# Mamba block, 4-bit feed-forward, attention and latent-expert layers over two batches

A Trainium2 kernel in Tile, and a series of changes to it. Each change is traced through the code, then its result is given.

The kernel runs a selective-scan block and then feed-forward, attention and latent-expert layers on two batches of 512 rows. The scan phase walks 128 steps, one for each of 16 batch-channel pairs and 8 groups of two states. In it VectorE forms the `bx` product in `times_B` and runs `scan`, ScalarE forms the decay exponentials, GpSimd multiplies by C, and TensorE sums the states into the PSUM tile `y` through identity matmuls. The `stream` generator and jobs spawned on a tick counter place projections, dequantisation and gating between the scan steps, with two PSUM banks handed out by `turns`. `pin()` holds the engines in `ORDERED` to the order of tracing, and the tracked reads and writes of each tile supply the waits across engines.

## The inputs

The reference program's inputs, by name, type and shape:

~~~text
L0_attn_hidden_states: float32 [2, 512, 512]
L0_attn_W_in: float32 [2048, 512]
L0_attn_conv_w: float32 [1024, 4]
L0_attn_conv_b: float32 [1024]
L0_attn_W_x: float32 [64, 1024]
L0_attn_W_dt: float32 [1024, 32]
L0_attn_b_dt: float32 [1024]
L0_attn_A_log: float32 [1024, 16]
L0_attn_D: float32 [1024]
L0_attn_W_out: float32 [512, 1024]
L0_ffn_gate_qweight: int32 [64, 1376]
L0_ffn_gate_scales: float16 [4, 1376]
L0_ffn_gate_zeros: int32 [4, 172]
L0_ffn_up_qweight: int32 [64, 1376]
L0_ffn_up_scales: float16 [4, 1376]
L0_ffn_up_zeros: int32 [4, 172]
L0_ffn_down_qweight: int32 [172, 512]
L0_ffn_down_scales: float16 [11, 512]
L0_ffn_down_zeros: int32 [11, 64]
L1_attn_Wq: float32 [512, 16, 32]
L1_attn_bq: float32 [16, 32]
L1_attn_Wk: float32 [512, 16, 1]
L1_attn_bk: float32 [16, 1]
L1_attn_Wv: float32 [512, 16, 1]
L1_attn_bv: float32 [16, 1]
L1_ffn_gate_w: float32 [512, 8]
L1_ffn_up_w: float32 [512, 1024]
L1_ffn_down_w: float32 [1024, 512]
L1_ffn_fc1_w: float32 [512, 256]
L1_ffn_fc2_w: float32 [256, 512]
L1_ffn_expert_w: float32 [256, 256]
L1_ffn_ln_gamma: float32 [512]
L1_ffn_ln_beta: float32 [512]
~~~

## The kernel

This version passes the check below. Parts that the changes do not touch are left out, as marked.

~~~python
from contextlib import ExitStack
import concourse.bass as bass
import concourse.tile as tile
from concourse import mybir
from concourse.bass import ts
from concourse.masks import make_identity
from concourse._compat import with_exitstack
F32 = mybir.dt.float32
F16 = mybir.dt.float16
I32 = mybir.dt.int32
AF = mybir.ActivationFunctionType
ALU = mybir.AluOpType
AX = mybir.AxisListType
PSUM = bass.MemoryType.PSUM
DRAM = bass.MemoryType.DRAM
P = 128
B = 2
S = 512
H = 512
NT = B * S // P
TB = S // P
KH = H // P
D_IN = 1024
NCH = D_IN // P
N_ST = 16
R_DT = 32
R_B, R_C = 32, 48
N_ROW = R_C + N_ST
KCONV = 4
NG = 2
NGI = N_ST // NG
INTER = 1376
PACK = 8
IC = [min(P, INTER - i * P) for i in range((INTER + P - 1) // P)]
HD = 16
NH = 32
INT, LAT, NE = 1024, 256, 8
PW = 2 * P
NP = (INTER + PW - 1) // PW
CUTS = [(0, 2), (2, 4), (4, NP)]
# ... lines 41 to 46 left out
):
    nc = tc.nc
    def pool(scope, name, bufs=1, space=None):
        kw = {"space": space} if space is not None else {"reuse_waits": "tile"}
        return scope.enter_context(tc.tile_pool(name=name, bufs=bufs, **kw))
    const = pool(ctx, "const")
# ... lines 53 to 57 left out
    for t in range(NT):
        xt = xpool.tile([P, H], F32, tag=f"x{t}", name=f"x{t}")
        x.append(xt)
    def load_x(b):
        for t in range(b * TB, (b + 1) * TB):
            (nc.scalar if t % 2 and not b else nc.sync).dma_start(out=x[t], in_=x_in[ts(t, P), :])
    load_x(0)
    ident = const.tile([P, P], F32, name="ident")
    make_identity(nc, ident)
    mhalf = const.tile([P, TB], F32, name="mhalf")
    nc.gpsimd.memset(mhalf, -0.5)
    half = const.tile([P, TB], F32, name="half")
    nc.gpsimd.memset(half, 0.5)
    mhalf3 = const.tile([P, TB, 3], F32, name="mhalf3")
    nc.gpsimd.memset(mhalf3, -0.5)
    NCP = KCONV + 2 + N_ST
    ch = const.tile([P, NCH, NCP], F32, name="ch")
    nc.gpsimd.dma_start(out=ch, in_=chan)
    wdt = const.tile([R_DT + 1, D_IN], F32, name="wdt")
    nc.gpsimd.dma_start(out=wdt, in_=W_dt)
    A = const.tile([P, NCH, N_ST], F32, name="A")
    w48 = const.tile([P, KH, 3 * HD], F32, name="w48")
    b48 = const.tile([P, 3 * HD], F32, name="b48")
    wgt = const.tile([P, KH, NE], F32, name="wgt")
    def w4(src, name, chunks=KH, cols=PW):
        t_ = wst.tile([P, KH, PW], F32, tag="w4", name=name)
        nc.sync.dma_start(out=t_[:, :chunks, :cols], in_=src)
        return t_
    def moments(srcs, name):
        mv = stat.tile([P, TB, 2], F32, tag="mv", name=f"mv_{name}")
        for i, s in enumerate(srcs):
            st = stat.tile([P, 6], F32, tag="st", name=f"st_{name}_{i}")
            nc.vector.bn_stats(st, s)
            nc.vector.bn_aggr(mv[:, i, :], st)
        return mv
    def rstd(mv, name, n=TB):
        ve = stat.tile([P, TB], F32, tag="ve", name=f"ve_{name}")
        nc.vector.tensor_scalar(ve[:, :n], mv[:, :n, 1], 1e-5, None, ALU.add)
        rs = stat.tile([P, TB], F32, tag="rs", name=f"rs_{name}")
        nc.gpsimd.tensor_tensor(rs[:, :n], ve[:, :n], mhalf[:, :n], ALU.pow)
        return rs
    def minus_mean(mv, rs, name, n=TB, beside_scan=False):
        if beside_scan:
            nm = stat.tile([P, TB], F32, tag="nm", name=f"nm_{name}")
# ... lines 102 to 107 left out
        nm = stat.tile([P, TB], F32, tag="nm", name=f"nm_{name}")
# ... lines 109 to 112 left out
    def scale_bias(mv, name, n=TB):
        rs = rstd(mv, name, n)
        return rs, minus_mean(mv, rs, name, n)
    def apply(dst, src, rs, nm, i):
        nc.scalar.activation(
            dst, src, AF.Identity, bias=nm[:, i : i + 1], scale=rs[:, i : i + 1]
        )
    def xs(b):
        return x[b * TB : (b + 1) * TB]
    def norm_tiles(b, idx, dst, bank, xnew, name, interleaved=False):
        n = len(idx)
        rs, nm = scale_bias(moments([xs(b)[i] for i in idx], name), name, n)
# ... lines 125 to 135 left out
    def normed_T(b, dst, bank, xnew, name, **kw):
        norm_tiles(b, range(TB), dst, bank, xnew, name, **kw)
    scans, now = [], [0]
    pool_at = [-9]
    def pool_turn():
        while pool_at[0] == (now[0] - 1) // 2:
            yield 1
        pool_at[0] = (now[0] - 1) // 2
    wgu_d = dram.tile([P, 2, KH, INTER], F32, tag="wgu", name="wgu_d")
    wd_d = dram.tile([INTER, H], F32, tag="wd", name="wd_d")
    wfe_d = dram.tile([P, KH, LAT], F32, tag="wfe", name="wfe_d")
    def zeros(dz, zrs, ng, n, name):
        nw, m = n // PACK, ng * len(zrs)
        zw = dz.tile([P, nw], I32, tag="zw", name=f"zw_{name}")
        for i, zr in enumerate(zrs):
            nc.sync.dma_start(out=zw[i * ng : (i + 1) * ng], in_=zr)
        zi = dz.tile([P, nw, PACK], I32, tag="zi", name=f"zi_{name}")
# ... lines 153 to 156 left out
        zf = dz.tile([P, n], F16, tag="zf", name=f"zf_{name}")
        nc.vector.tensor_scalar(zf[:m], zi[:m].rearrange("p w e -> p (w e)"), 1.0, None, ALU.add)
        zd = dram.tile([m, n], F16, tag=f"zd_{name}", name=f"zd_{name}")
        nc.sync.dma_start(out=zd, in_=zf[:m])
        return [zd[i * ng : (i + 1) * ng] for i in range(len(zrs))]
    RG = P // PACK
    CW = CUTS[0][1] * PW
    def word_loads(parts, n0, n1, qw, z, s, step, eng, engz):
        def at(p0, m):
            return slice(p0, p0 + step * (m - 1) + 1, step)
        n = n1 - n0
        for p0, src, r0, r1, sc, zd in parts:
            eng.dma_start(out=qw[at(p0, r1 - r0), :n], in_=src[r0:r1, n0:n1])
        for rows_, dst, en in ((4, s, eng), (5, z, engz)):
            for part in parts:
                p0, r0, r1, rows = part[0], part[2], part[3], part[rows_]
                g0, g1 = r0 // RG, r1 // RG
                for ga, gb, m in ((g0, g1, RG), (g1, g1 + 1, r1 - g1 * RG)):
                    if m:
                        q0 = p0 + step * (ga * RG - r0)
                        en.dma_start(
                            out=dst[at(q0, (gb - ga) * m), :n],
                            in_=rows[ga:gb, n0:n1].unsqueeze(1).to_broadcast([gb - ga, m, n]),
                        )
    def nibble(q, qw, j):
        nc.vector.tensor_scalar(q, qw, 4 * j, 15, ALU.logical_shift_right, ALU.bitwise_and)
    class GateUpWords:
        def parts(self, zds):
            hp_ = KH * RG
            return [(0, gate_q, 0, hp_, gate_s, zds[0]), (1, up_q, 0, hp_, up_s, zds[1])]
        def cut(self, a, tiles, zds, eng, engz):
            n0, n1 = CUTS[a][0] * PW, min(CUTS[a][1] * PW, INTER)
            qw, z, s, q, w = tiles
            word_loads(self.parts(zds), n0, n1, qw, z, s, 2, eng, engz)
            return [(n0, n1, qw, z, s, q, w, j) for j in range(PACK)]
        def start(self, dq, zds):
            def tl(dt, tag, bufs):
                return lambda name: dq.tile([P, CW], dt, tag=tag, name=f"{tag}_{name}", bufs=bufs)
            self.todo = []
            for a in range(2):
                nm = f"gu{a}"
                self.todo += self.cut(
                    a,
                    (tl(I32, "qw", 2)(nm), tl(F16, "z", 2)(nm), tl(F16, "s", 2)(nm),
                     tl(I32, "q", 3), tl(F32, "w", 4)),
                    zds, nc.gpsimd, nc.sync,
                )
        def last(self, tile_of, zds):
            assert not self.todo
            zs = tile_of(F16, 1, "zs_gu2", 2 * S)
            self.todo = self.cut(
                2,
                (tile_of(I32, 0, "qw_gu2"), zs[:, :S], zs[:, S:],
                 lambda n: tile_of(I32, 2 + int(n[-1]) % 2, f"q_{n}"),
                 lambda n: tile_of(F32, 4 + int(n[-1]) % 4, f"w_{n}")),
                zds, nc.sync, nc.sync,
            )
        def steps(self):
            n0, n1, qw, z, s, q_, w_, j = self.todo.pop(0)
            n, nm = n1 - n0, f"gu{n0}_{j}"
            q = q_(nm)
            beside = bool(scans)
            while beside and (now[0] % 2 == 0 or pool_at[0] == (now[0] - 1) // 2 - 1):
                yield 1
            nibble(q[:, :n], qw[:, :n], j)
            yield 2
            w = w_(nm)
            if beside:
                nc.scalar.copy(w[:, :n], q[:, :n])
                yield 2
                yield from pool_turn()
                nc.gpsimd.tensor_sub(w[:, :n], w[:, :n], z[:, :n])
                yield 1
                yield from pool_turn()
            else:
                nc.vector.tensor_sub(w[:, :n], q[:, :n], z[:, :n])
                yield 2
            nc.gpsimd.tensor_mul(w[:, :n], w[:, :n], s[:, :n])
            if beside:
                yield 2
            hp_ = KH * RG
            rows = slice(j % 2 * hp_, (j % 2 + 1) * hp_)
            (nc.sync if beside else nc.gpsimd).dma_start(
                out=wgu_d[rows, :, j // 2, n0:n1].rearrange("r a n -> (r a) n"), in_=w[:, :n]
            )
            yield 2
        def word(self):
            for _ in self.steps():
                pass
    def once(dq):
        def tl(dt, tag, name, bufs=1):
            return dq.tile([P, CW], dt, tag=tag, name=name, bufs=bufs)
        def words(parts, n, name):
            qw, z, s = tl(I32, "qw", f"qw_{name}"), tl(F16, "z", f"z_{name}"), tl(F16, "s", f"s_{name}")
            word_loads(parts, 0, n, qw, z, s, 1, nc.sync, nc.sync)
            r = sum(part[3] - part[2] for part in parts)
            for j in range(PACK):
                q = tl(I32, "q", f"q_{name}_{j}", 2)
                nibble(q[:r, :n], qw[:r, :n], j)
                w = tl(F32, "w", f"w_{name}_{j}", 3)
                nc.vector.tensor_sub(w[:r, :n], q[:r, :n], z[:r, :n])
                nc.gpsimd.tensor_mul(w[:r, :n], w[:r, :n], s[:r, :n])
                yield j, w
        zdd = zeros(dq, [down_z], len(IC), H, "d")[0]
        nr = INTER // PACK
        wd_v = wd_d.rearrange("(r e) n -> e r n", e=PACK)
        for j, w in words([(0, down_q, 0, P, down_s, zdd)], H, "d0"):
            nc.sync.dma_start(out=wd_v[j, :P, :], in_=w[:, :H])
            yield
# ... lines 266 to 270 left out
        for j, w in words(parts, hw, "d1"):
            for a in range(2):
                nc.sync.dma_start(out=wd_v[j, P:nr, ts(a, hw)], in_=w[a * m : (a + 1) * m, :hw])
            yield
        nc.sync.dma_start(out=w48[:, :, HD : 2 * HD], in_=Wk.rearrange("(k p) d -> p k d", p=P))
        nc.sync.dma_start(out=w48[:, :, 2 * HD :], in_=Wv.rearrange("(k p) d -> p k d", p=P))
        nc.sync.dma_start(out=b48[:, HD : 2 * HD], in_=bk.partition_broadcast(P))
        nc.sync.dma_start(out=b48[:, 2 * HD :], in_=bv.partition_broadcast(P))
        nc.sync.dma_start(out=wgt, in_=gate_w.rearrange("(k p) e -> p k e", p=P))
        wqs = [(w48[:, k, 0:HD], Wq[ts(k, P)]) for k in range(KH)]
        wqs.append((b48[:, 0:HD], bq.partition_broadcast(P)))
        for i, (dst, src) in enumerate(wqs):
            wq = tl(F32, "w", f"wq{i}", 3)[:, : HD * NH].rearrange("p (d h) -> p d h", h=NH)
            nc.sync.dma_start(out=wq, in_=src)
            nc.vector.tensor_reduce(dst, wq, AX.X, ALU.add)
            yield
    hTs, o16 = {}, {}
    def gu_weights(b, j):
        cols = slice(j * PW, min((j + 1) * PW, INTER))
        n = cols.stop - cols.start
        return [w4(wgu_d[:, a, :, cols], f"w{nm}{b}_{j}", KH, n) for a, nm in enumerate("gu")]
    def gu_proj(ps, w, e, m, hT):
        for kc in range(KH):
            nc.tensor.matmul(
                ps[:m], w[:, kc, e * P : e * P + m], hT[:, kc, :],
                start=(kc == 0), stop=(kc == KH - 1),
            )
        return ps
    def gptq_norm(b):
        mv = moments(o16[b], f"fo{b}")
        mv16 = stat.tile([P, TB, 2], F16, tag="mv16", name=f"mv16_{b}")
        nc.vector.tensor_copy(mv16, mv)
        ve = stat.tile([P, TB], F16, tag="ve16", name=f"ve16_{b}")
        nc.vector.tensor_scalar(ve, mv16[:, :, 1], 1.0013580322265625e-05, None, ALU.add)
        sd16 = stat.tile([P, TB], F16, tag="sd16", name=f"sd16_{b}")
        nc.gpsimd.tensor_tensor(sd16, ve, half, ALU.pow)
        rs = stat.tile([P, TB], F32, tag="rs", name=f"rs16_{b}")
        nc.vector.reciprocal(rs, sd16)
# ... lines 309 to 313 left out
    def xT_tile(name):
        return xTp.tile([P, KH, S], F32, tag="xT", name=name)
    ORDERED = (
# ... lines 317 to 319 left out
    def pin():
        seen = nc.cur_bb.bb.instructions
        for ins in seen[behind.get("n", 0) :]:
            if ins.engine not in ORDERED:
                continue
            prev = behind.get(ins.engine)
            if prev is not None:
                tc.add_manual_dep(
                    ins, prev.name,
                    mybir.DependencyInfo(mybir.DependencyClass.NoSync, mybir.DependencyReason.DATA),
                    reason="order of tracing",
                )
            behind[ins.engine] = ins
        behind["n"] = len(seen)
    def unpinned():
        behind.clear()
        behind["n"] = len(nc.cur_bb.bb.instructions)
    with ExitStack() as mamba:
        up_ = pool(mamba, "mu", 11)
        g0p = pool(mamba, "mg0", NCH)
        smp = pool(mamba, "msm")
        bcp = pool(mamba, "bc")
        jp = pool(mamba, "jp", 3)
        dtp = pool(mamba, "dtp", 2)
        dgp = pool(mamba, "dgp", 2)
        ps_m = pool(mamba, "pm", 2, PSUM)
        def new_u(name):
            return up_.tile([P, S], F32, tag="u", name=name)
        def new_g0(name):
            return g0p.tile([P, S], F32, tag="g0", name=name)
        def jrow(name):
            return jp.tile([P, S], F32, tag="j", name=name)
        def trow(name):
            return jp.tile([P, S], F32, tag="t", name=name, bufs=2)
        def mbank(name):
            return ps_m.tile([P, S], F32, tag="m", name=name)
        u = [[None] * NCH for _ in range(B)]
        g = [[None] * NCH for _ in range(B)]
        dtT, scr, xT = [], [], []
        for b in range(B):
            t_ = smp.tile([R_DT + 1, S], F32, tag=f"dtT{b}", name=f"dtT{b}")
            nc.gpsimd.memset(t_[R_DT : R_DT + 1, :], 1.0)
            dtT.append(t_)
        wx = smp.tile([P, NCH, N_ROW], F32, name="wx")
        nc.gpsimd.dma_start(out=wx, in_=W_x)
        Bbs = [[None] * NGI for _ in range(B)]
        Cbs = [[None] * NGI for _ in range(B)]
        st = {}
        def w_in(part, b, c):
            key = "w", part, b, c // 2
            if key not in st:
                st[key] = w4(W_in[part * NCH // 2 + c // 2], f"w_{'xg'[part]}{b}_{c // 2}")
            return st[key]
        def evict_x(c, ps, uc):
            nc.scalar.activation(
                uc, ps, AF.Identity,
                bias=ch[:, c, KCONV : KCONV + 1], scale=ch[:, c, KCONV - 1 : KCONV],
            )
        def conv(c, ps, uc):
            for s in range(1, KCONV):
                nc.vector.scalar_tensor_tensor(
                    uc[:, s:], ps[:, : S - s], ch[:, c, KCONV - 1 - s : KCONV - s],
                    uc[:, s:], ALU.mult, ALU.add,
                )
        def diag(k):
            c = k % NCH
            t_ = dgp.tile([P, P], F32, tag="dg", name=f"dg{k}")
            nc.scalar.activation(t_, ident, AF.Copy, scale=ch[:, c, KCONV + 1 : KCONV + 2])
            st["diag", k] = t_
        def ranks_of(b, c, i, ps):
            nc.tensor.matmul(
                ps[:, i, :], u[b][c][:, ts(i, P)], wx[:, c, :],
                start=(c == 0), stop=(c == NCH - 1),
            )
        def ranks_norm(b, ps):
            sq = jrow(f"sq{b}")[:, : TB * N_ROW].rearrange("p (i r n) -> p i r n", i=TB, n=N_ST)
            nc.scalar.activation(sq.rearrange("p i r n -> p i (r n)"), ps, AF.Square)
            yield 2
            ss = stat.tile([P, TB, 3], F32, tag="ss", name=f"ss{b}")
            nc.vector.tensor_reduce(
                ss[:, :, 0], sq[:, :, : R_DT // N_ST].rearrange("p i r n -> p i (r n)"), AX.X, ALU.add
            )
            nc.vector.tensor_reduce(ss[:, :, 1:], sq[:, :, R_DT // N_ST :], AX.X, ALU.add)
            r = stat.tile([P, TB, 3], F32, tag="rr", name=f"rr{b}")
            nc.vector.tensor_scalar(r[:, :, 0], ss[:, :, 0], 1.0 / R_DT, 1e-6, ALU.mult, ALU.add)
            nc.vector.tensor_scalar(r[:, :, 1:], ss[:, :, 1:], 1.0 / N_ST, 1e-6, ALU.mult, ALU.add)
            yield 1
            nc.gpsimd.tensor_tensor(r, r, mhalf3, ALU.pow)
            yield 3
            nb = jrow(f"nb{b}")[:, : TB * N_ROW].rearrange("p (i r) -> p i r", i=TB)
            eng = nc.gpsimd if b else nc.vector
            eng.tensor_mul(
                nb[:, :, :R_DT], ps[:, :, :R_DT], r[:, :, 0:1].to_broadcast([P, TB, R_DT])
            )
            eng.tensor_mul(
                nb[:, :, R_DT:].rearrange("p i (r n) -> p i r n", n=N_ST),
                ps[:, :, R_DT:].rearrange("p i (r n) -> p i r n", n=N_ST),
                r[:, :, 1:3].unsqueeze(3).to_broadcast([P, TB, 2, N_ST]),
            )
            st["nb", b] = nb
        def ranks_rows(b, pt):
            for i in range(TB):
                nc.tensor.transpose(pt[:N_ROW, ts(i, P)], st["nb", b][:, i, :], ident)
            return pt
        def ranks_out(b, pt):
            bc = jrow(f"bc{b}")
            nc.vector.tensor_copy(bc[R_B:N_ROW], pt[R_B:N_ROW])
            sc = dram.tile([N_ROW - R_B, S], F32, tag=f"scr{b}", name=f"scr{b}")
            nc.sync.dma_start(out=sc, in_=bc[R_B:N_ROW])
            scr.append(sc)
            nc.scalar.copy(dtT[b][:R_DT, :], pt[:R_DT])
        def states(b, gi):
            for lst, lo, nm in ((Bbs[b], 0, "B"), (Cbs[b], R_C - R_B, "C")):
                t_ = bcp.tile([P, NG, S], F32, tag=f"{nm}{gi}", name=f"{nm}{b}_{gi}")
                n0 = lo + gi * NG
                ins = nc.sync.dma_start(
                    out=t_, in_=scr[b][n0 : n0 + NG, :].partition_broadcast(P)
                )
                lst[gi] = t_
            return ins
        def dt_in(b, c):
            ps = mbank(f"pv{b}_{c}")
            nc.tensor.matmul(ps, wdt[:, ts(c, P)], dtT[b], start=True, stop=True)
            return ps
        def dt_out(b, c, ps):
            dt = dtp.tile([P, S], F32, tag="dt", name=f"dt{b}_{c}")
            nc.scalar.activation(dt, ps, AF.Softplus)
            st["dt", b, c] = dt
        gw = GateUpWords()
        with ExitStack() as p1:
            dq = pool(p1, "dq", 1)
            dz = pool(p1, "dz", 1)
            ps_1 = pool(p1, "p1mm", 2, PSUM)
            ps_r = pool(p1, "p1r", 1, PSUM)
            def bank1(i, name):
                return mbank(name) if i % 2 else ps_1.tile([P, S], F32, tag="mm", name=name)
            xT.append(xT_tile("xT0"))
            mvs, rn, xns, tps = {}, {}, {}, {}
            for i in range(TB + 2):
# ... lines 459 to 462 left out
                if 0 <= i - 1 < TB:
# ... lines 464 to 469 left out
                    for kc in range(KH):
                        nc.tensor.transpose(tp[:, kc, :], xn[:, ts(kc, P)], ident)
                if 0 <= i - 2 < TB:
                    nc.scalar.copy(xT[0][:, :, ts(i - 2, P)], tps[i - 2])
            nc.scalar.activation(A, ch[:, :, KCONV + 2 :], AF.Exp)
            zds = zeros(dz, [gate_z, up_z], KH, INTER, "gu")
            gw.start(dq, zds)
            nc.vector.tensor_scalar(A, A, -1.0, None, ALU.mult)
            diag(0)
            pr = ps_r.tile([P, TB, S], F32, tag="psm", name="psm0")[:, :, :N_ROW]
            for c in range(NCH):
                w = w_in(0, 0, c)
                ps = bank1(c, f"px0_{c}")
                for k in range(KH):
                    nc.tensor.matmul(
                        ps, w[:, k, ts(c % 2, P)], xT[0][:, k, :], start=(k == 0), stop=(k == KH - 1)
                    )
                    if k == 1 and c >= 2:
                        for i in range(TB):
                            ranks_of(0, c - 2, i, pr)
                uc = u[0][c] = new_u(f"u0_{c}")
                evict_x(c, ps, uc)
                early = [gw.steps() for _ in range(3 if c == 0 else 0)]
                for word in early:
                    next(word)
# ... lines 495 to 504 left out
            for _ in range(2):
                next(late)
            for c in (NCH - 2, NCH - 1):
                for i in range(TB):
                    ranks_of(0, c, i, pr)
            pg = mbank("pg0_0")
            for k in range(KH):
                nc.tensor.matmul(
                    pg, w_in(1, 0, 0)[:, k, 0:P], xT[0][:, k, :], start=(k == 0), stop=(k == KH - 1)
                )
# ... lines 515 to 522 left out
            ranks_out(0, ranks_rows(0, mbank("pt0")))
            for gi in range(NGI):
                last = states(0, gi)
            dt_out(0, 0, dt_in(0, 0))
            with tc.issue_after(last.ins):
                load_x(1)
            pin()
        g1p = pool(mamba, "mg1", 1)
        def g1_tile(dt, i, name, cols=S):
            return g1p.tile([P, cols], dt, tag=f"g1{i}", name=name)
        with ExitStack() as p2:
            bxp = pool(p2, "bx", 6)
            ps_y = pool(p2, "p2y", 1, PSUM)
            ps_du = pool(p2, "p2du", 1, PSUM)
            ps_da1 = pool(p2, "p2da1", 1, PSUM)
            ps_da0 = pool(p2, "p2da0", 1, PSUM)
            das = []
            for i, ps_da in enumerate((ps_da0, ps_da1)):
                da = ps_da.tile([P, NG, S], F32, tag=f"da{i}", name=f"da{i}")
                nc.vector.memset(da[:, :, 0:1], 0.0)
                das.append(da)
            jobs = []
            scans.append(1)
            def spawn(gen, lag=0):
                jobs.append([now[0] + lag, gen])
            def tick():
                now[0] += 1
                for job in list(jobs):
                    if job[0] <= now[0]:
                        try:
                            job[0] = now[0] + next(job[1])
                        except StopIteration:
                            jobs.remove(job)
            def silu_of(dst, src, th, rows=P):
                nc.scalar.activation(th[:rows], src[:rows], AF.Tanh, scale=0.5)
                nc.scalar.mul(dst[:rows], src[:rows], 0.5)
                nc.scalar.activation(th[:rows], th[:rows], AF.Identity, bias=1.0)
                yield 2
                yield from pool_turn()
                nc.gpsimd.tensor_mul(dst[:rows], th[:rows], dst[:rows])
            turns = []
            def bank_free():
                return len(turns) < 2 or turns[-2][1] is not None
            def release(name):
                next(t for t in turns if t[0] == name)[1] = now[0]
            def bank(name):
                while not bank_free():
                    yield None
                turns.append([name, None])
                return mbank(name)
            MM = 0.86
            STEP = 3.5
            def in_proj(b, ps, w, e):
                for k in range(KH):
                    nc.tensor.matmul(
                        ps, w[:, k, ts(e, P)], xT[b][:, k, :], start=(k == 0), stop=(k == KH - 1)
                    )
                    yield MM
            def gate_job(b, c, ps):
                gc = g[b][c] = new_g0(f"g0_{c}") if b == 0 else g1_tile(F32, c, f"g1_{c}")
                release(f"pg{b}_{c}")
                yield from silu_of(gc, ps, trow(f"th{b}_{c}"))
            def gate(b, c):
                w = w_in(1, b, c)
                if c + 2 - c % 2 < NCH:
                    w_in(1, b, c + 2 - c % 2)
                ps = yield from bank(f"pg{b}_{c}")
                yield from in_proj(b, ps, w, c % 2)
                spawn(gate_job(b, c, ps), 2)
# ... lines 592 to 605 left out
            def proj_x(c):
                w = w_in(0, 1, c)
                if c + 2 - c % 2 < NCH:
                    w_in(0, 1, c + 2 - c % 2)
                while now[0] < 2 * (NGI * (c - 3) + 4):
                    yield None
                ps = yield from bank(f"px1_{c}")
                yield from in_proj(1, ps, w, c % 2)
                spawn(x_job(c, ps), 2)
            def until(key, lag):
                while st.get(key, 1 << 30) + lag > now[0]:
                    yield None
            def norm_job(b, name):
                mv = stat.tile([P, TB, 2], F32, tag="mv", name=f"mv_{name}")
                for i, src in enumerate(xs(b)):
                    s6 = stat.tile([P, 6], F32, tag="st", name=f"st_{name}_{i}")
# ... lines 622 to 643 left out
                    def out(i=i, tp=tp):
                        nc.scalar.copy(dst[:, :, ts(i, P)], tp)
                        release(f"tp_{name}_{i}")
                        st[name, i, "free"] = st[name, "out"] = now[0]
                        yield 1
# ... lines 649 to 653 left out
            def ranks1_job(pm):
                sb = jrow("pr1")[:, : TB * N_ROW].rearrange("p (i r) -> p i r", i=TB)
                nc.scalar.copy(sb, pm)
                release("psm1")
                yield 2
                yield from ranks_norm(1, sb)
                st["nb1"] = now[0]
            def ranks1():
                yield from until(("u1", NCH - 1), 3)
                pm = yield from bank("psm1")
                pm = pm[:, : TB * N_ROW].rearrange("p (i r) -> p i r", i=TB)
                for i in range(TB):
                    for c in range(NCH):
                        ranks_of(1, c, i, pm)
                        if c % 4 == 3:
                            yield MM
                spawn(ranks1_job(pm), 2)
            def rows1():
                yield from until("nb1", 1)
                pt = yield from bank("pt1")
                ranks_rows(1, pt)
                def out():
                    ranks_out(1, pt)
                    release("pt1")
                    st["rows1"] = now[0]
                    yield 1
                spawn(out(), 2)
                yield MM / 2
            def norm_one(b, i, name):
                mv = moments([xs(b)[i]], f"{name}_{i}")
                rs = rstd(mv, f"{name}_{i}", 1)
                nm = minus_mean(mv, rs, f"{name}_{i}", 1, True)
                yield 4
                xn = jrow(f"xn_{name}_{i}")
                apply(
                    xn.rearrange("p (k a r) -> p r k a", k=KH, a=2),
                    xs(b)[i].rearrange("p (r k a) -> p r k a", k=KH, a=2), rs, nm, 0,
                )
                st[name, i] = now[0]
                st[name, i, "xn"] = xn
            def add_normed(b, i, src, o):
                name = f"mo{b}_{i}"
                mv = moments([src], name)
                yield 1
                rs = rstd(mv, name, 1)
                nm = minus_mean(mv, rs, name, 1, True)
                yield 4
                apply(o, src, rs, nm, 0)
                yield 2
                nc.gpsimd.tensor_add(xs(b)[i], xs(b)[i], o)
                yield 1
            w_out = W_outT.rearrange("(j k p) h -> j p k h", p=P, k=2)
            def wo_pair(b, i, j):
                w = wst.tile([P, 2, H], F32, tag="w4", name=f"wo{b}_{i}_{j}")
                nc.sync.dma_start(out=w, in_=w_out[j])
                return w
            def out_job(i, ps):
                o = jrow(f"o0_{i}")
                if i < TB - 1:
                    nc.scalar.copy(o, ps)
                    release(f"po0_{i}")
                    yield 3
                    yield from add_normed(0, i, o, o)
                else:
                    yield from add_normed(0, i, ps, o)
                    release(f"po0_{i}")
                yield 1
                yield from norm_one(0, i, "f0")
# ... lines 722 to 734 left out
                    def out(a=a, ps=ps):
                        t_ = trow(f"fe{a}")
                        nc.scalar.copy(t_, ps)
                        release(f"pfe{a}")
                        nc.sync.dma_start(
                            out=wfe_d[:, 2 * a : 2 * a + 2, :].rearrange("p k n -> p (k n)"), in_=t_
                        )
                        yield 1
# ... lines 743 to 763 left out
            def ffn_gate_job(i, ps):
                it = its[i] = (new_g0 if i < NCH else new_u)(f"it0_{i}")
                release(f"fg0_{i}")
                yield from silu_of(it, ps, trow(f"ti0_{i}"), IC[i])
                st["it", i] = now[0]
            def ffn_up_job(i, ps):
                while ("it", i) not in st or now[0] < st["it", i] + 2:
                    yield 1
                nc.vector.tensor_mul(its[i][: IC[i]], its[i][: IC[i]], ps[: IC[i]])
                release(f"fu0_{i}")
# ... lines 774 to 789 left out
            def stream():
# ... lines 791 to 794 left out
                yield from turned("n1", xT[1])
                for c in range(NCH):
                    yield from proj_x(c)
                yield from until("words", 2)
# ... lines 799 to 803 left out
                yield from rows1()
                for c in range(NCH - 4, NCH):
                    yield from gate(1, c)
                yield from fc1_expert()
# ... lines 808 to 811 left out
            def words_job():
                with tc.issue_after(last.ins):
                    gw.last(g1_tile, zds)
                yield 8
                running = []
                for _ in range(len(gw.todo)):
                    yield 6
                    running.append(gw.steps())
                    spawn(running[-1])
                while any(word.gi_frame is not None for word in running):
                    yield 1
                st["words"] = now[0]
            order = [(b, c) for b in range(B) for c in range(NCH)]
            NS = len(order) * NGI
            bxs = {}
            def exps(s):
                k, gi = divmod(s, NGI)
                b, c = order[k]
                for i in range(NG):
                    n = gi * NG + i
                    nc.scalar.activation(
                        das[s % 2][:, i, 1:], st["dt", b, c][:, 1:], AF.Exp, scale=A[:, c, n : n + 1]
                    )
            def new_du(k):
                b, c = order[k]
                du = st["du"] = ps_du.tile([P, S], F32, tag="du", name=f"du{b}_{c}")
                nc.scalar.copy(du, st["dt", b, c])
            def times_B(s):
                k, gi = divmod(s, NGI)
                b, c = order[k]
                if gi == 0:
                    nc.vector.tensor_mul(st["du"], u[b][c], st["du"])
                bx = bxs[s] = bxp.tile([P, NG, S], F32, tag="bx", name=f"bx{b}_{c}_{gi}")
                nc.vector.tensor_mul(bx, st["du"].unsqueeze(1).to_broadcast([P, NG, S]), Bbs[b][gi])
            def scan(s):
                flat = bxs[s].rearrange("p n t -> p (n t)")
                nc.vector.tensor_tensor_scan(
                    flat, das[s % 2].rearrange("p n t -> p (n t)"), flat, 0.0, ALU.mult, ALU.add
                )
            def times_C(s):
                b, c = order[s // NGI]
                nc.gpsimd.tensor_mul(bxs[s], bxs[s], Cbs[b][s % NGI])
                if paired(s):
                    nc.gpsimd.tensor_add(bxs[s][:, 0, :], bxs[s][:, 0, :], bxs[s][:, 1, :])
            def paired(s):
                k, gi = divmod(s, NGI)
                return order[k][0] == 1 and (k - NCH not in (2, 3) and gi in (1, 5) or k - NCH < 2 and gi % 2 == 1)
            def sums(s):
                k, gi = divmod(s, NGI)
                b, c = order[k]
                ns = 1 if paired(s) else NG
                cost = ns * MM
                if gi == 0:
                    y = st["y"] = ps_y.tile([P, S], F32, tag="y", name=f"py{b}_{c}")
                    nc.tensor.matmul(y, st["diag", k], u[b][c], start=True, stop=False)
                    cost += MM
                bx = bxs.pop(s)
                for i in range(ns):
                    last = gi == NGI - 1 and i == ns - 1
                    nc.tensor.matmul(st["y"], ident, bx[:, i, :], start=False, stop=last)
                return cost
            def fin(k):
                b, c = order[k]
                nc.vector.tensor_mul(g[b][c], g[b][c], st["y"])
                st[f"fin{k}"] = now[0]
            def dt_job(k, ps):
                dt_out(*order[k], ps)
                release(f"pv{k}")
                yield 1
            pe = stream()
            spawn(words_job(), 4)
            spawn(norm_job(1, "n1"), 12)
            new_du(0)
            exps(0)
            exps(1)
            times_B(0)
            free, dt_due = 0.0, None
            for s in range(NS + 3):
                k, gi = divmod(s, NGI)
                free = min(free, MM) + STEP
                if gi == 1 and k + 1 < len(order):
                    dt_due = k + 1
                if gi == 2 and k:
                    fin(k - 1)
                for part in ((1, 0) if gi == 2 or 2 <= s < NS + 2 and paired(s - 2) else (0, 1)):
                    if part == 0:
                        if 0 <= s - 2 < NS:
                            free -= sums(s - 2)
                    else:
                        while free > 0 and s < NS:
                            if dt_due and bank_free():
                                turns.append([f"pv{dt_due}", None])
                                spawn(dt_job(dt_due, dt_in(*order[dt_due])), 2)
                                free -= MM
                                dt_due = None
                            cost = next(pe, None)
                            if cost is None:
                                break
                            free -= cost
                tick()
                if gi == 4 and k + 1 < len(order):
                    diag(k + 1)
                if 0 < s < NS - 1:
                    times_B(s + 1)
                    if gi == NGI - 2 and k + 1 < len(order):
                        new_du(k + 1)
                tick()
                if s < NS:
                    scan(s)
                    if s == 0:
                        times_B(1)
                    if s + 2 < NS:
                        exps(s + 2)
                    times_C(s)
                    if order[k] == (0, NCH - 1):
                        states(1, gi)
                pin()
            for _ in pe:
# ... lines 930 to 932 left out
        with ExitStack() as p3:
# ... lines 934 to 936 left out
            def obank(name):
                return ps_o.tile([P, H], F32, tag="o", name=name)
            dqg = once(dq)
            po = [obank(f"po1_{i}") for i in range(TB)]
            for j in range(NCH // 2):
                w = wo_pair(1, 0, j)
                for e in range(2):
                    c = 2 * j + e
                    for i in range(TB):
                        nc.tensor.matmul(
                            po[i], g[1][c][:, ts(i, P)], w[:, e, :],
                            start=(c == 0), stop=(c == NCH - 1),
                        )
            for i in range(TB):
                o = jrow(f"o1_{i}")
                nc.scalar.copy(o, po[i])
                for _ in add_normed(1, i, o, o):
                    pass
# ... lines 955 to 957 left out
            for i, m in enumerate(IC):
                j, e = divmod(i, 2)
                if not e:
                    w = wst.tile([P, 2, H], F32, tag="w4", name=f"wd0_{j}")
                    n = len(IC[i : i + 2])
                    nc.sync.dma_start(
                        out=w[:m, :n],
# ... lines 965 to 975 left out
            for t in range(TB):
                o = o16p.tile([P, H], F16, tag="o16", name=f"o16_0_{t}")
# ... lines 978 to 987 left out
    def bank(name):
        return ps_mm.tile([P, S], F32, tag="mm", name=name)
    def tbank(name):
        return ps_tp.tile([P, S], F32, tag="tp", name=name)
    def nrow(name):
        return lp.tile([P, S], F32, tag="xn", name=name)
    def obank(name):
        return ps_o.tile([P, H], F32, tag="o", name=name)
    def row(name):
        return act.tile([P, S], F32, tag="a", name=name)
    wdn = []
    w2p = pool(ctx, "w2", 4)
    def w2(src, name, rows=P):
        t_ = w2p.tile([P, H], F32, tag="w2", name=name)
        nc.sync.dma_start(out=t_[:rows], in_=src)
        return t_
    gam = wdp.tile([P, H], F32, name="gam")
    bet = wdp.tile([P, H], F32, name="bet")
    def layer_T(b, name, **kw):
        hTs[name, b] = hp.tile([P, KH, S], F32, tag="hT", name=f"hT_{name}{b}")
        normed_T(b, hTs[name, b], tbank, nrow, f"{name}{b}", **kw)
    def gptq(b):
# ... lines 1010 to 1012 left out
        def down(i):
            m = IC[i]
            w = w2(wd_d[i * P : i * P + m, :], f"wd{b}_{i}", m)
            for t in range(TB):
                nc.tensor.matmul(
                    fo[t], its[i][:m, ts(t, P)], w[:m],
                    start=(i == 0), stop=(i == len(IC) - 1),
                )
# ... lines 1021 to 1034 left out
        for t in range(TB):
            o = lp.tile([P, H], F16, tag=f"o16_{t}", name=f"o16_{b}_{t}")
            nc.scalar.copy(o, fo[t])
            o16[b].append(o)
    def attention(b):
# ... lines 1040 to 1048 left out
        qkv = lp.tile([P, TB, 3 * HD], F32, tag="qkv", name=f"qkv{b}")
        nc.vector.tensor_add(qkv, ps, b48.unsqueeze(1).to_broadcast([P, TB, 3 * HD]))
        full = [P, TB, HD, HD]
        sc = lp.tile(full, F32, tag="sc", name=f"sc{b}")
# ... lines 1053 to 1057 left out
        mx = lp.tile([P, TB, HD], F32, tag="mx", name=f"mx{b}")
# ... lines 1059 to 1061 left out
        den = lp.tile([P, TB, HD], F32, tag="den", name=f"den{b}")
# ... lines 1063 to 1065 left out
        o = lp.tile([P, TB, HD], F32, tag="ao", name=f"ao{b}")
# ... lines 1067 to 1074 left out
    def latent(b):
# ... lines 1076 to 1083 left out
        lg = lp.tile([P, TB, NE], F32, tag="lg", name=f"lgt{b}")
        nc.scalar.copy(lg, ps)
        top = lp.tile([P, TB, 8], F32, tag="top", name=f"top{b}")
        for i in range(TB):
            nc.vector.max(top[:, i, :], lg[:, i, :])
        rw = lp.tile([P, TB, 1], F32, tag="rw", name=f"rw{b}")
        nc.vector.tensor_add(rw, top[:, :, 0:1], top[:, :, 1:2])
        def proj(w, src, e, name):
            ps = bank(name)
            for kc in range(KH):
                nc.tensor.matmul(
                    ps, w[:, kc, ts(e, P)], src[kc], start=(kc == 0), stop=(kc == KH - 1)
                )
            return ps
# ... lines 1098 to 1111 left out
        if not wdn:
            for kc in range(INT // P):
                t_ = wdp.tile([P, H], F32, tag=f"wdn{kc}", name=f"wdn{kc}")
# ... lines 1115 to 1120 left out
        for i in range(TB):
# ... lines 1122 to 1128 left out
            os.append(o)
        def last(i, o, pd):
            def normed(nm_):
                mv = moments([o], nm_)
                rs = rstd(mv, nm_, 1)
                apply(o, o, rs, minus_mean(mv, rs, nm_, 1, True), 0)
# ... lines 1135 to 1167 left out
def kernel(**inputs):
# ... lines 1169 to 1173 left out
    def per_channel(v):
        return v.reshape(NCH, P, -1).transpose(1, 0, 2)
    def rows(w):
        return w.reshape(-1, P, w.shape[1]).transpose(1, 0, 2)
    def columns(w):
        return w.reshape(-1, P, w.shape[1] // PW, PW).transpose(2, 1, 0, 3)
# ... lines 1180 to 1202 left out
    for name, v in given.items():
        v = np.ascontiguousarray(v)
        arrays[f"in_{name}"] = v
        args.append(
            nc.dram_tensor(f"in_{name}", v.shape, mybir.dt.from_np(v.dtype), kind="ExternalInput").ap()
        )
    args.append(nc.dram_tensor("out_0", (B * S, H), F32, kind="ExternalOutput").ap())
# ... lines 1210 to 1214 left out
~~~

## The check

Each version is built for the chip and then run in the instruction-level simulator with its race detector on. The run must end, and the outputs must be finite and agree with the reference within bounds. A version can fail by a data race (a PSUM bank conflict among them), a semaphore race, a deadlock, NaN or inf, wrong values, a read of memory that it has not written, or a refusal by the build. The simulator fills memory that was never written with NaN and refuses most reads of bytes that still belong to an earlier tile. Tile gives a tile its slot at its first write; tiles of one tag take their slots in the order in which the code first writes them, while other ready work may be reordered; a deadlock over slots is found when the kernel is built.

## Change 1, to the kernel above

This one passes the check and is taken as given; some later changes start from it.

~~~diff
--- before.py
+++ after.py
@@ -251,9 +251,9 @@
             word_loads(parts, 0, n, qw, z, s, 1, nc.sync, nc.sync)
             r = sum(part[3] - part[2] for part in parts)
             for j in range(PACK):
-                q = tl(I32, "q", f"q_{name}_{j}", 2)
+                q = tl(I32, "q", f"q_{name}_{j}", 1)
                 nibble(q[:r, :n], qw[:r, :n], j)
-                w = tl(F32, "w", f"w_{name}_{j}", 3)
+                w = tl(F32, "w", f"w_{name}_{j}", 1)
                 nc.vector.tensor_sub(w[:r, :n], q[:r, :n], z[:r, :n])
                 nc.gpsimd.tensor_mul(w[:r, :n], w[:r, :n], s[:r, :n])
                 yield j, w
@@ -280,7 +280,7 @@
         wqs = [(w48[:, k, 0:HD], Wq[ts(k, P)]) for k in range(KH)]
         wqs.append((b48[:, 0:HD], bq.partition_broadcast(P)))
         for i, (dst, src) in enumerate(wqs):
-            wq = tl(F32, "w", f"wq{i}", 3)[:, : HD * NH].rearrange("p (d h) -> p d h", h=NH)
+            wq = tl(F32, "w", f"wq{i}", 1)[:, : HD * NH].rearrange("p (d h) -> p d h", h=NH)
             nc.sync.dma_start(out=wq, in_=src)
             nc.vector.tensor_reduce(dst, wq, AX.X, ALU.add)
             yield
@@ -341,6 +341,7 @@
         bcp = pool(mamba, "bc")
         jp = pool(mamba, "jp", 3)
         dtp = pool(mamba, "dtp", 2)
+        spt = pool(mamba, "spt", 1)
         dgp = pool(mamba, "dgp", 2)
         ps_m = pool(mamba, "pm", 2, PSUM)
         def new_u(name):
@@ -443,7 +444,16 @@
             return ps
         def dt_out(b, c, ps):
             dt = dtp.tile([P, S], F32, tag="dt", name=f"dt{b}_{c}")
-            nc.scalar.activation(dt, ps, AF.Softplus)
+            ex = [spt.tile([P, S], F32, tag=f"z{i}", name=f"z{i}_{b}_{c}") for i in range(4)]
+            nc.scalar.activation(ex[0], ps, AF.Abs)
+            nc.scalar.activation(ex[1], ps, AF.Relu)
+            nc.scalar.activation(ex[0], ex[0], AF.Exp, scale=-1.0)
+            nc.scalar.activation(ex[2], ex[0], AF.Identity, bias=1.0)
+            nc.scalar.activation(ex[3], ex[2], AF.Ln)
+            nc.scalar.activation(ex[2], ex[2], AF.Identity, bias=1.0, scale=-1.0)
+            nc.gpsimd.tensor_add(ex[0], ex[0], ex[2])
+            nc.gpsimd.tensor_add(ex[0], ex[0], ex[3])
+            nc.gpsimd.tensor_add(dt, ex[0], ex[1])
             st["dt", b, c] = dt
         gw = GateUpWords()
         with ExitStack() as p1:
@@ -531,7 +541,7 @@
         def g1_tile(dt, i, name, cols=S):
             return g1p.tile([P, cols], dt, tag=f"g1{i}", name=name)
         with ExitStack() as p2:
-            bxp = pool(p2, "bx", 6)
+            bxp = pool(p2, "bx", 3)
             ps_y = pool(p2, "p2y", 1, PSUM)
             ps_du = pool(p2, "p2du", 1, PSUM)
             ps_da1 = pool(p2, "p2da1", 1, PSUM)
@@ -841,8 +851,21 @@
                 b, c = order[k]
                 if gi == 0:
                     nc.vector.tensor_mul(st["du"], u[b][c], st["du"])
+                if s in bxs:
+                    return
                 bx = bxs[s] = bxp.tile([P, NG, S], F32, tag="bx", name=f"bx{b}_{c}_{gi}")
                 nc.vector.tensor_mul(bx, st["du"].unsqueeze(1).to_broadcast([P, NG, S]), Bbs[b][gi])
+            def last_B(k):
+                b, c = order[k]
+                gi = NGI - 1
+                bx = bxp.tile([P, NG, S], F32, tag="bp", name=f"bp{b}_{c}", bufs=1)
+                nc.scalar.copy(bx[:, NG - 1, :], st["du"])
+                yield 1
+                for i in range(NG):
+                    pool_at[0] = (now[0] - 1) // 2
+                    nc.gpsimd.tensor_mul(bx[:, i, :], bx[:, NG - 1, :], Bbs[b][gi][:, i, :])
+                    yield 2
+                bxs[k * NGI + gi] = bx
             def scan(s):
                 flat = bxs[s].rearrange("p n t -> p (n t)")
                 nc.vector.tensor_tensor_scan(
@@ -851,24 +874,18 @@
             def times_C(s):
                 b, c = order[s // NGI]
                 nc.gpsimd.tensor_mul(bxs[s], bxs[s], Cbs[b][s % NGI])
-                if paired(s):
-                    nc.gpsimd.tensor_add(bxs[s][:, 0, :], bxs[s][:, 0, :], bxs[s][:, 1, :])
-            def paired(s):
-                k, gi = divmod(s, NGI)
-                return order[k][0] == 1 and (k - NCH not in (2, 3) and gi in (1, 5) or k - NCH < 2 and gi % 2 == 1)
             def sums(s):
                 k, gi = divmod(s, NGI)
                 b, c = order[k]
-                ns = 1 if paired(s) else NG
-                cost = ns * MM
+                cost = NG * MM
                 if gi == 0:
                     y = st["y"] = ps_y.tile([P, S], F32, tag="y", name=f"py{b}_{c}")
                     nc.tensor.matmul(y, st["diag", k], u[b][c], start=True, stop=False)
                     cost += MM
                 bx = bxs.pop(s)
-                for i in range(ns):
-                    last = gi == NGI - 1 and i == ns - 1
-                    nc.tensor.matmul(st["y"], ident, bx[:, i, :], start=False, stop=last)
+                for i in range(NG):
+                    n = gi * NG + i
+                    nc.tensor.matmul(st["y"], ident, bx[:, i, :], start=False, stop=(n == N_ST - 1))
                 return cost
             def fin(k):
                 b, c = order[k]
@@ -893,7 +910,7 @@
                     dt_due = k + 1
                 if gi == 2 and k:
                     fin(k - 1)
-                for part in ((1, 0) if gi == 2 or 2 <= s < NS + 2 and paired(s - 2) else (0, 1)):
+                for part in ((1, 0) if gi == 2 else (0, 1)):
                     if part == 0:
                         if 0 <= s - 2 < NS:
                             free -= sums(s - 2)
~~~

## Change 2, to the kernel above

~~~diff
--- before.py
+++ after.py
@@ -531,7 +531,7 @@
         def g1_tile(dt, i, name, cols=S):
             return g1p.tile([P, cols], dt, tag=f"g1{i}", name=name)
         with ExitStack() as p2:
-            bxp = pool(p2, "bx", 6)
+            bxp = pool(p2, "bx", 4)
             ps_y = pool(p2, "p2y", 1, PSUM)
             ps_du = pool(p2, "p2du", 1, PSUM)
             ps_da1 = pool(p2, "p2da1", 1, PSUM)
@@ -841,8 +841,21 @@
                 b, c = order[k]
                 if gi == 0:
                     nc.vector.tensor_mul(st["du"], u[b][c], st["du"])
+                if s in bxs:
+                    return
                 bx = bxs[s] = bxp.tile([P, NG, S], F32, tag="bx", name=f"bx{b}_{c}_{gi}")
                 nc.vector.tensor_mul(bx, st["du"].unsqueeze(1).to_broadcast([P, NG, S]), Bbs[b][gi])
+            def last_B(k):
+                b, c = order[k]
+                gi = NGI - 1
+                bx = bxp.tile([P, NG, S], F32, tag="bp", name=f"bp{b}_{c}", bufs=1)
+                nc.scalar.copy(bx[:, NG - 1, :], st["du"])
+                yield 1
+                for i in range(NG):
+                    yield from pool_turn()
+                    nc.gpsimd.tensor_mul(bx[:, i, :], bx[:, NG - 1, :], Bbs[b][gi][:, i, :])
+                    yield 1
+                bxs[k * NGI + gi] = bx
             def scan(s):
                 flat = bxs[s].rearrange("p n t -> p (n t)")
                 nc.vector.tensor_tensor_scan(
~~~

The change lowers the `bx` buffers from six to four, lets `times_B` return early when `bxs` already holds the step, and defines `last_B` without spawning it. Two things are to be checked: whether four slots cover every `bx` tile live between `times_B` and `sums` in the pinned order, and whether `bxs[s]` holds a fully written tile for every step before `scan(s)`.

For `s` from 1 on, tile `s + 1` is first written by `times_B(s + 1)`, traced in step `s` between the two ticks, and last read by `sums(s + 1)` in step `s + 3`. When it is first written, `sums(s - 2)` already stands before the first `tick()` of step `s`, so only tiles `s - 1`, `s` and `s + 1` still have readers to come. Tile `s + 1` takes the slot of tile `s - 3`, whose matmuls were traced in step `s - 1`. Four slots cover three live tiles, and the wait points backward in the pinned order.

`NS` is 16 batch-channel pairs times 8 groups, 128 steps. `times_B(0)` precedes the loop, `times_B(1)` follows `scan(0)`, and `if 0 < s < NS - 1:` gives 2 to 127, each once. `last_B` is new and not spawned, so `times_B` alone inserts into `bxs`; `if s in bxs:` is false each time and the multiply fills all of `[P, NG, S]`. `scan(s)` is traced after it in every case and depends on its write.

Verdict: it passes the check.

Result: the version passed the check.

## Change 3, on top of change 1

~~~diff
--- before.py
+++ after.py
@@ -925,6 +925,8 @@
                             if cost is None:
                                 break
                             free -= cost
+                if gi == 3 and 5 < k < len(order):
+                    spawn(last_B(k))
                 tick()
                 if gi == 4 and k + 1 < len(order):
                     diag(k + 1)
~~~

The change spawns `last_B(k)` at `gi == 3` for `k` above 5, so that GpSimd forms the last group's product in a `bp` tile. Two things are to be checked: whether `last_B` copies `st["du"]` after its multiply by `u` and registers `bxs` before `times_B` reaches that step, and whether the single `bp` slot is released by `sums` before the next `last_B` writes it.

`times_B(8k)` multiplied `st["du"]` by `u` in step 8k - 1. The job spawned in step 8k + 3 copies that product into `bx[:, NG - 1, :]` at the first tick, so GpSimd reads SBUF and not PSUM. Its multiplies come at the second ticks of steps 8k + 3 and 8k + 4, row 0 before row 1 is overwritten in place. At the second tick of step 8k + 5 it sets `bxs[k * NGI + gi] = bx`. `times_B(8k + 7)` is called in step 8k + 6 and returns early; `new_du(k + 1)` follows that call, so the copy saw channel k.

The `bp` tile is scanned in step 8k + 7 and read for the last time by `sums(8k + 7)` in step 8k + 9. The next `last_B` first writes the slot in step 8k + 11, two steps later in trace order. Three `bx` slots and one `bp` slot of 4 KiB, with four `spt` slots of 2 KiB, make 24 KiB, exactly what six `bx` slots take in the printed kernel.

Verdict: it passes the check.

Result: the version passed the check.

## Change 4, on top of change 3

~~~diff
--- before.py
+++ after.py
@@ -874,6 +874,11 @@
             def times_C(s):
                 b, c = order[s // NGI]
                 nc.gpsimd.tensor_mul(bxs[s], bxs[s], Cbs[b][s % NGI])
+                if paired(s):
+                    nc.gpsimd.tensor_add(bxs[s][:, 0, :], bxs[s][:, 0, :], bxs[s][:, 1, :])
+            def paired(s):
+                k, gi = divmod(s, NGI)
+                return order[k][0] == 1 and (k - NCH not in (2, 3) and gi in (1, 5) or k - NCH < 2 and gi % 2 == 1)
             def sums(s):
                 k, gi = divmod(s, NGI)
                 b, c = order[k]
~~~

The change defines `paired` again and makes `times_C` add the second half of a paired `bx` tile into its first half, in place, on GpSimd. Two things are to be checked: whether the matmuls in `sums` count each state's product exactly once in `st["y"]`, and whether the added GpSimd instruction finishes on `bxs[s]` before TensorE reads that tile.

`sums` in this version runs `for i in range(NG)`: it issues one identity matmul for row 0 and one for row 1 of every tile, both added into `st["y"]`. `paired(s)` holds only in batch 1, for `gi` 1, 3, 5 and 7 of channels 0 and 1 and for `gi` 1 and 5 of channels 4 to 7, which is 16 tiles. There `times_C` writes row 0 plus row 1 into row 0 and leaves row 1 as it was. Row 0 then holds states 2·gi and 2·gi + 1, and row 1 holds state 2·gi + 1 again. The two matmuls count the odd state twice: state 3 for `gi` 1, state 11 for `gi` 5.

The added GpSimd instruction is traced in step `s`, the matmuls of `sums(s)` in step `s + 2`, and they wait on its write to the tile. The ordering therefore holds and TensorE reads the folded row in full. `fin` multiplies `g[1][c]` by this wrong `y`, and the output projection carries the error into batch 1.

Verdict: it gives wrong values.

Result: the version gave wrong values.

~~~text
output 0 (2, 512, 512): relative error 3.138e-01 (under 2e-2 is asked for); farthest at (1, 458, 58): 4.293864727020264 for -6.006625175476074
~~~

## Change 5, on top of change 1

~~~diff
--- before.py
+++ after.py
@@ -541,7 +541,7 @@
         def g1_tile(dt, i, name, cols=S):
             return g1p.tile([P, cols], dt, tag=f"g1{i}", name=name)
         with ExitStack() as p2:
-            bxp = pool(p2, "bx", 3)
+            bxp = pool(p2, "bx", 4)
             ps_y = pool(p2, "p2y", 1, PSUM)
             ps_du = pool(p2, "p2du", 1, PSUM)
             ps_da1 = pool(p2, "p2da1", 1, PSUM)
@@ -851,21 +851,8 @@
                 b, c = order[k]
                 if gi == 0:
                     nc.vector.tensor_mul(st["du"], u[b][c], st["du"])
-                if s in bxs:
-                    return
                 bx = bxs[s] = bxp.tile([P, NG, S], F32, tag="bx", name=f"bx{b}_{c}_{gi}")
                 nc.vector.tensor_mul(bx, st["du"].unsqueeze(1).to_broadcast([P, NG, S]), Bbs[b][gi])
-            def last_B(k):
-                b, c = order[k]
-                gi = NGI - 1
-                bx = bxp.tile([P, NG, S], F32, tag="bp", name=f"bp{b}_{c}", bufs=1)
-                nc.scalar.copy(bx[:, NG - 1, :], st["du"])
-                yield 1
-                for i in range(NG):
-                    pool_at[0] = (now[0] - 1) // 2
-                    nc.gpsimd.tensor_mul(bx[:, i, :], bx[:, NG - 1, :], Bbs[b][gi][:, i, :])
-                    yield 2
-                bxs[k * NGI + gi] = bx
             def scan(s):
                 flat = bxs[s].rearrange("p n t -> p (n t)")
                 nc.vector.tensor_tensor_scan(
~~~

The change raises the `bx` buffers from three to four and removes `last_B` together with the early return in `times_B`. Two things are to be checked: whether every `bxs[s]` that `scan`, `times_C` and `sums` use is still first written by `times_B` alone, and whether the fourth `bx` slot fits in SBUF beside the `spt` tiles and the other open pools.

`times_B(0)` runs before the loop, `times_B(1)` after `scan(0)`, and `if 0 < s < NS - 1:` calls it for 2 to 127, so all 128 steps get a tile. Each call now draws a `bx` tile without condition and its multiply fills `[P, NG, S]`. The removed `last_B` was never called, so no entry of `bxs` came from it. `scan(s)` and `times_C(s)` come in step `s`, `sums(s)` in step `s + 2`, all traced after the write. Tile `s + 1` takes the slot of tile `s - 3`, read by `sums` in step `s - 1`, so the slot wait points back in the pinned order.

A `bx` tile is 2 × 512 × 4 bytes, 4 KiB per partition, and four slots take 16 KiB. The four `spt` tags of one slot each take 512 × 4 bytes, together 8 KiB. The sum is 24 KiB. The kernel at the head, which passes the check, holds no `spt` pool and opens six `bx` slots at this place, also 24 KiB, beside the same open pools. The fourth slot fits.

Verdict: it passes the check.

Result: the version passed the check.

## Change 6, to the kernel above

~~~diff
--- before.py
+++ after.py
@@ -866,9 +866,9 @@
                     nc.tensor.matmul(y, st["diag", k], u[b][c], start=True, stop=False)
                     cost += MM
                 bx = bxs.pop(s)
-                for i in range(ns):
-                    last = gi == NGI - 1 and i == ns - 1
-                    nc.tensor.matmul(st["y"], ident, bx[:, i, :], start=False, stop=last)
+                for i in range(NG):
+                    n = gi * NG + i
+                    nc.tensor.matmul(st["y"], ident, bx[:, i, :], start=False, stop=(n == N_ST - 1))
                 return cost
             def fin(k):
                 b, c = order[k]
~~~

The change makes `sums` issue a matmul for all `NG` rows of every `bx` tile, with `stop` set at state `N_ST - 1`, while `times_C` and `paired` stay as they are. Two things are to be checked: whether each state's product enters `st["y"]` exactly once, and whether the last matmul of each channel's accumulation, and only that one, carries `stop`.

`paired(s)` is true in batch 1 for `gi` 1, 3, 5 and 7 of channels 0 and 1 and for `gi` 1 and 5 of channels 4 to 7. On those 16 tiles `times_C` still executes `nc.gpsimd.tensor_add(bxs[s][:, 0, :], bxs[s][:, 0, :], bxs[s][:, 1, :])`, so row 0 holds states 2·gi and 2·gi + 1 while row 1 keeps state 2·gi + 1. The new loop no longer stops at `ns = 1`; it sends rows 0 and 1 through `ident` into `st["y"]`. The odd state enters once within row 0 and once as row 1. For `gi` 1 that doubles state 3, for `gi` 5 state 11.

`n = gi * NG + i` reaches `N_ST - 1`, 15, only at `gi` 7 and `i` 1, the last matmul of the channel, so `stop` is set once and in the right place. Within `sums`, `start=True` remains on the `diag` matmul alone. The accumulation is well formed, yet its sum counts the doubled states once too often. `fin` multiplies it into `g[1][c]`, and batch 1 of the output is wrong.

Verdict: it gives wrong values.

Result: the version gave wrong values.

~~~text
output 0 (2, 512, 512): relative error 3.138e-01 (under 2e-2 is asked for); farthest at (1, 458, 58): 4.2938642501831055 for -6.006625175476074
~~~

## Change 7, on top of change 2

~~~diff
--- before.py
+++ after.py
@@ -531,7 +531,7 @@
         def g1_tile(dt, i, name, cols=S):
             return g1p.tile([P, cols], dt, tag=f"g1{i}", name=name)
         with ExitStack() as p2:
-            bxp = pool(p2, "bx", 4)
+            bxp = pool(p2, "bx", 3)
             ps_y = pool(p2, "p2y", 1, PSUM)
             ps_du = pool(p2, "p2du", 1, PSUM)
             ps_da1 = pool(p2, "p2da1", 1, PSUM)
@@ -852,9 +852,9 @@
                 nc.scalar.copy(bx[:, NG - 1, :], st["du"])
                 yield 1
                 for i in range(NG):
-                    yield from pool_turn()
+                    pool_at[0] = (now[0] - 1) // 2
                     nc.gpsimd.tensor_mul(bx[:, i, :], bx[:, NG - 1, :], Bbs[b][gi][:, i, :])
-                    yield 1
+                    yield 2
                 bxs[k * NGI + gi] = bx
             def scan(s):
                 flat = bxs[s].rearrange("p n t -> p (n t)")
~~~

The change lowers the `bx` buffers from four to three and, in the unspawned `last_B`, replaces `pool_turn` by a direct write of `pool_at` and a longer yield. Two things are to be checked: whether `sums(s - 2)` precedes the first write by `times_B(s + 1)` without a circular wait in the pinned order, and whether the turns that `pool_turn` hands out stay as before.

With three slots tile `s + 1` takes the slot of tile `s - 2`. Its last readers are the matmuls of `sums(s - 2)` and, where `paired(s - 2)` holds, the GpSimd add that reads row 1. The add was traced in step `s - 2`, directly after the C multiply. The matmuls are traced in step `s`, before the first `tick()`, whether `part` runs as `(1, 0)` or `(0, 1)`. `times_B(s + 1)` stands after that `tick()`. The matmuls wait on GpSimd, which waits on `scan(s - 2)`, and VectorE reached that scan two steps before. All waits point to instructions traced earlier, so the pinned order has no circle. The first reuse is `times_B(3)` in step 2, after `sums(0)`.

`pool_turn` reads `pool_at[0]` and sets it to `(now[0] - 1) // 2`. The new assignment to `pool_at[0]` lies inside the generator `last_B`, which is not spawned, so its body is never entered. `silu_of` and `steps` see the same `pool_at` values and get the same turns. `times_B` still fills every `bxs[s]`, because `if s in bxs:` stays false.

Verdict: it passes the check.

Result: the version passed the check.
